# A change to a kernel

A Trainium2 kernel in raw Bass. Each change is traced through the code before it is run; then its result is given, and at the end why.

## The inputs

From the reference program:

~~~python
kernel_name = 'mk_gnn_preln_d2_gnn_r8_4e2f96'
~~~

The reference program's inputs, by name, type and shape:

~~~text
x: float32 [12500, 64]
src: int32 [400000]
dst: int32 [400000]
edge_attr_32: float32 [400000, 32]
L0_gnn_W1n: float32 [64, 128]
L0_gnn_b1n: float32 [128]
L0_gnn_W2n: float32 [128, 64]
L0_gnn_b2n: float32 [64]
L0_gnn_W1e: float32 [32, 64]
L0_gnn_b1e: float32 [64]
L0_gnn_W2e: float32 [64, 64]
L0_gnn_b2e: float32 [64]
L0_gnn_res_w: float32 [1]
L0_gnn_dp_scale: float32 [1]
L0_gnn_gamma: float32 [64]
L0_gnn_beta: float32 [64]
L1_gnn_W1: float32 [128, 64]
L1_gnn_b1: float32 [64]
L1_gnn_W2: float32 [64, 64]
L1_gnn_b2: float32 [64]
~~~

## The kernel

This version passes the check below. Parts that the changes do not touch are left out, as marked.

~~~python
from contextlib import ExitStack
import concourse.bass as bass
from concourse import mybir
F32 = mybir.dt.float32
BF16 = mybir.dt.bfloat16
I32 = mybir.dt.int32
U32 = mybir.dt.uint32
ALU = mybir.AluOpType
ACT = mybir.ActivationFunctionType
AX_X = mybir.AxisListType.X
P = 128
SC = 512
J = SC // P
NP = 125
CH = 20
GB = 4
EPS = 1e-5
SLOPE = 0.1
ROUND = 12582912.0
BIG = 3.3895313892515355e38
FLT_MAX = 3.4028234663852886e38
def stream_sizes(n_edges):
    tiles = -(-n_edges // (2 * SC))
    return tiles, tiles * SC
def build(nc, x, src_streams, dst, attr_streams, W1n, b1n, W2n, b2n, W1e, b1e, W2e, b2e,
          res_w, dp_scale, gamma, beta, W1, b1, W2, b2, out):
    N, D = x.shape
    E = dst.shape[0]
    EA = W1e.shape[0]
    HN = W1n.shape[1]
    ST, SE = stream_sizes(E)
    SEAM = E - SE
    ROW1 = 1 - 2 * SEAM
    NC = N // NP
    NCH = NC // CH
    NG = NC // GB
    GPC = CH // GB
    HC = E // P
    HT = 2 * J
    H_LAST = HC - HT * (ST - 1)
    assert NC * NP == N and NC % CH == 0 and CH == 5 * GB and HC * P == E
    assert D == 64 and EA == 32 and HN == 128 and ST % 2 == 1 and ST >= 5 and 0 < H_LAST <= HT
    assert NC <= 128 and 2 * SE + N < 2 ** 24
    node_table = nc.dram_tensor("node_table", (N, D), F32, kind="Internal").ap()
    node_table1 = nc.dram_tensor("node_table1", (N, D), F32, kind="Internal").ap()
    scan_rows = nc.dram_tensor("scan_rows", (2 * SE, D), F32, kind="Internal").ap()
    scan_rows1 = nc.dram_tensor("scan_rows1", (2 * SE, D), F32, kind="Internal").ap()
    first_rows = nc.dram_tensor("first_rows", (2 * SE + N, D), F32, kind="Internal").ap()
    same_row = nc.dram_tensor("same_row", (E,), BF16, kind="Internal").ap()
    with ExitStack() as ctx:
        ctx.enter_context(nc.allow_non_contiguous_dma(reason="columns of constants"))
        def sb(name, shape, dt=F32):
            return ctx.enter_context(nc.sbuf_tensor(name, shape, dt))
        def sem(name):
            return ctx.enter_context(nc.semaphore(name))
        def sems(name, n=2):
            return [sem(f"{name}_{i}") for i in range(n)]
        psum = ctx.enter_context(nc.psum_tensor("psum", [P, 8, SC], F32))
        bank = [psum[:, i, :] for i in range(8)]
        x_sb = sb("x_sb", [NP, NC * D])
        h_sb = sb("h_sb", [NP, NC * D])
        agg_sb = sb("agg_sb", [NP, NC * D])
        first_sb = sb("first_sb", [P, NC * D])
        sq_sb = sb("sq_sb", [NP, CH * D])
        stat_sum = sb("stat_sum", [NP, CH])
        stat_sd = sb("stat_sd", [NP, CH])
        hT_sb = [sb(f"hT_sb{i}", [P, 2 * NP]) for i in range(2)]
        hid_n_sb = [sb(f"hid_n_sb{i}", [P, GB * NP]) for i in range(2)]
# ... lines 69 to 93 left out
        before = sb("before", [NP, NP])
# ... lines 95 to 127 left out
        act_sb = sb("act_sb", [P, SC])
        const_in, dst_in, idx_in = sem("const_in"), sem("dst_in"), sem("idx_in")
        x_in = sems("x_in", NCH)
        pool_ready, dve_ready, weights_ready = sem("pool_ready"), sem("dve_ready"), sem("weights_ready")
        pool_step, pool_const = sem("pool_step"), sem("pool_const")
        prep_step, same_stored = sem("prep_step"), sem("same_stored")
        n0_dve, n0_act = sem("n0_dve"), sem("n0_act")
        n0_tp, n0_hT, n0_mm1, n0_lin, n0_hid, n0_mm2, n0_xt = [sem("n0_" + s) for s in ("tp", "hT", "mm1", "lin", "hid", "mm2", "xt")]
        table_stored, table1_stored = sem("table_stored"), sem("table1_stored")
        idx_ready = sem("idx_ready")
        attr_in, seg_in, got_in, stored = sems("attr_in"), sems("seg_in"), sems("got_in"), sems("stored")
        zeroed = sem("zeroed")
        hid_lin = sem("hid_lin")
        hid_mm, hid_ready, e_mm, e_ready, mask_done = [sem(s) for s in ("hid_mm", "hid_ready", "e_mm", "e_ready", "mask_done")]
        xT_done, msg_done, run_done, back_done, rows_ready = [sem(s) for s in ("xT_done", "msg_done", "run_done", "back_done", "rows_ready")]
        hot_ready, hist_mm, hist_added = sem("hot_ready"), sem("hist_mm"), sem("hist_added")
        plan_step, before_mm, before_ready = sem("plan_step"), sem("before_mm"), sem("before_ready")
        seam_in, seam1_in = sem("seam_in"), sem("seam1_in")
        ext_in, ext1_in = sems("ext_in", NCH), sems("ext1_in", NCH)
        n1_dve, n1_act = sem("n1_dve"), sem("n1_act")
        n1_tp, n1_hT, n1_mm, n1_first, n1_src, n1_span = [sem("n1_" + s) for s in ("tp", "hT", "mm", "first", "src", "span")]
        scattered, held_row_ready, held_mm, held_init_ready = [sem(s) for s in ("scattered", "held_row_ready", "held_mm", "held_init_ready")]
        idx1_ready = sem("idx1_ready")
        seg1_in, held_rows_in, got1_in, stored1 = sems("seg1_in"), sems("held_rows_in"), sems("got1_in"), sems("stored1")
        m01_done, lim_done, aT_done, aT_ready, held_done = [sem(s) for s in ("m01_done", "lim_done", "aT_done", "aT_ready", "held_done")]
        bT_done, pre_done, act_done, m_mm, m_ready = [sem(s) for s in ("bT_done", "pre_done", "act_done", "m_mm", "m_ready")]
        run1_done, back1_done, rows1_ready = sem("run1_done"), sem("back1_done"), sem("rows1_ready")
        n2_dve, out_stored = sem("n2_dve"), sem("out_stored")
        K0D, K0A = 6, 3
        def since(count, first):
            return not isinstance(count, int) or count >= first
        def supertiles(eng, body):
            body(0, 0, 0)
            body(1, 0, 1)
            with eng.Fori(1, ST // 2) as i:
                body(i * 2, i, 0)
                body(i * 2 + 1, i, 1)
            body(ST - 1, ST // 2, 0, True)
        def blocks(t, c0, n=CH):
            return t[0:NP, c0 * D:(c0 + n) * D].rearrange("p (c d) -> p c d", d=D)
        def over_d(col, c0):
            return col[:, c0:c0 + CH].unsqueeze(2).broadcast_to((NP, CH, D))
        def over_c(row, n=CH):
            return row[:, :].unsqueeze(1).broadcast_to((NP, n, D))
        def edge_order(ps):
            return ps[:, :].rearrange("f (j p) -> f p j", j=J)
        def products(q):
            b = 2 + 2 * (q % 2)
            return psum[0:NP, b:b + 2, 0:4 * D].rearrange("p h (i w) -> p h i w", i=2)
        def by_half(t, q):
            return t[0:NP, q * GB * D:(q + 1) * GB * D].rearrange("p (i h d) -> p h i d", i=2, h=2)
        def node_view(table):
            return table.rearrange("(p c) d -> p (c d)", p=NP)
        def tile_rows(table, t):
            return table[bass.ds(t * (2 * SC), 2 * SC), :].rearrange("(p j) d -> p (j d)", p=P)
        block = ctx.enter_context(nc.Block())
        @block.sync
        def _(sp):
            for ch in range(NCH):
                cols = slice(ch * CH * D, (ch + 1) * CH * D)
                for a, b in ((0, 112), (112, NP)):
                    sp.dma_start(x_sb[a:b, cols], node_view(x)[a:b, cols]).then_inc(x_in[ch], 16)
            sp.wait_ge(dve_ready, 1)
            sp.dma_start(dst_sb, dst.rearrange("(p c) -> p c", p=P)).then_inc(dst_in, 16)
# ... lines 192 to 194 left out
            sp.dma_start(same_row.rearrange("(p c) -> p c", p=P), same_sb[:, :]).then_inc(same_stored, 16)
            for ch in range(NCH):
                sp.wait_ge(n0_xt, (ch + 1) * GPC)
                cols = slice(ch * CH * D, (ch + 1) * CH * D)
                for a, b in ((0, 112), (112, NP)):
                    sp.dma_start(node_view(node_table)[a:b, cols], agg_sb[a:b, cols]).then_inc(table_stored, 16)
            sp.wait_ge(same_stored, 16)
            sp.wait_ge(pool_const, 1)
            def load(t, u, k):
                if since(t, 2):
                    sp.wait_ge(hid_mm, t - 1)
                    sp.nop(nofuse=True)
                sp.dma_start(attr_sb[k][:, :], attr_streams[:, bass.ds(t * SC, SC)]).then_inc(attr_in[k], 16)
                if since(t, 2):
                    sp.wait_ge(mask_done, t - 1)
                    sp.nop(nofuse=True)
                for s in range(2):
                    sp.dma_start(seg_sb[k][s:s + 1, :], same_row[bass.ds(t * SC + s * SEAM, SC)].rearrange("(a n) -> a n", a=1)).then_inc(seg_in[k], 16)
            def store(t, u, k):
                sp.dma_start(tile_rows(first_rows, t), zeros[:, :]).then_inc(zeroed, 16)
                sp.wait_ge(rows_ready, t + 1)
                sp.nop(nofuse=True)
                sp.dma_start(tile_rows(scan_rows, t), rows_sb[k][:, :]).then_inc(stored[k], 16)
# ... lines 218 to 230 left out
            sp.dma_start(seam_row[:, :], scan_rows[2 * (SEAM - 1), :].partition_broadcast(NP)).then_inc(seam_in, 16)
            for ch in range(NCH):
                sp.wait_ge(n1_src, (ch + 1) * GPC)
                cols = slice(ch * CH * D, (ch + 1) * CH * D)
                for a, b in ((0, 112), (112, NP)):
                    sp.dma_start(node_view(node_table1)[a:b, cols], agg_sb[a:b, cols]).then_inc(table1_stored, 16)
            sp.wait_ge(scattered, NC * 16)
            def load1(t, u, k):
                if since(t, 2):
                    sp.wait_ge(lim_done, t - 1)
                    sp.nop(nofuse=True)
                for s in range(2):
                    sp.dma_start(seg_sb[k][s:s + 1, :], same_row[bass.ds(t * SC + s * SEAM, SC)].rearrange("(a n) -> a n", a=1)).then_inc(seg1_in[k], 16)
                if since(t, 2):
                    sp.wait_ge(aT_done, t - 1)
                    sp.nop(nofuse=True)
                sp.dma_start(held_in[k][:, :], tile_rows(first_rows, t)).then_inc(held_rows_in[k], 16)
            def store1(t, u, k):
                sp.wait_ge(rows1_ready, t + 1)
                sp.nop(nofuse=True)
                sp.dma_start(tile_rows(scan_rows1, t), rows_sb[k][:, :]).then_inc(stored1[k], 16)
# ... lines 252 to 264 left out
            sp.dma_start(seam_row1[:, :], scan_rows1[2 * (SEAM - 1), :].partition_broadcast(NP)).then_inc(seam1_in, 16)
            for ch in range(NCH):
                sp.wait_ge(n2_dve, (ch + 1) * K2D)
                cols = slice(ch * CH * D, (ch + 1) * CH * D)
                for a, b in ((0, 112), (112, NP)):
                    sp.dma_start(node_view(out)[a:b, cols], h_sb[a:b, cols]).then_inc(out_stored, 16)
            sp.wait_ge(out_stored, 32 * NCH)
        @block.gpsimd
        def _(pool):
            pool.memset(ident[:, :], 0.0).then_inc(pool_step, 1)
            pool.memset(before[:, :], 1.0).then_inc(pool_step, 1)
            pool.memset(sel01[:, :, :], 0.0).then_inc(pool_step, 1)
            pool.memset(sel_lim[:, :, :], 0.0).then_inc(pool_step, 1)
            pool.iota(iota_i[:, :], [[1, P]], base=0, channel_multiplier=0).then_inc(pool_step, 1)
            pool.iota(node_id_i[:, :], [[1, NC]], base=0, channel_multiplier=NC).then_inc(pool_step, 1)
            pool.wait_ge(pool_step, 4)
            pool.affine_select(out=ident[:, :], in_=ident[:, :], compare_op=ALU.not_equal, fill=1.0, base=0,
                               pattern=[[-1, P]], channel_multiplier=1).then_inc(pool_ready, 1)
            pool.affine_select(out=before[:, :], in_=before[:, :], compare_op=ALU.is_gt, fill=0.0, base=0,
                               pattern=[[1, NP]], channel_multiplier=-1).then_inc(pool_ready, 1)
            pool.affine_select(out=sel01[:, :, :], in_=sel01[:, :, :], compare_op=ALU.not_equal, fill=0.5, base=0,
                               pattern=[[-1, 2], [0, D]], channel_multiplier=1).then_inc(pool_step, 1)
            pool.wait_ge(pool_step, 7)
            pool.affine_select(out=sel01[:, :, :], in_=sel01[:, :, :], compare_op=ALU.not_equal, fill=0.5, base=-2,
                               pattern=[[0, 2], [0, D]], channel_multiplier=1).then_inc(pool_ready, 1)
            pool.affine_select(out=sel_lim[:, :, :], in_=sel_lim[:, :, :], compare_op=ALU.not_equal, fill=BIG, base=0,
                               pattern=[[-1, 2], [0, D]], channel_multiplier=1).then_inc(pool_ready, 1)
            pool.memset(zeros[:, :], 0.0).then_inc(pool_const, 1)
            pool.wait_ge(table_stored, 32 * NCH)
            def gather(table, ready, used, landed, t, k):
                pool.wait_ge(ready, t + 1)
                if since(t, 2):
                    pool.wait_ge(used, t - 1)
                pool.nop(nofuse=True)
                for j in range(J):
                    for s in range(2):
                        pool.indirect_dma_start(
                            got_sb[k][:, (2 * j + s) * D:(2 * j + s + 1) * D], None, table,
                            bass.IndirectOffsetOnAxis(ap=idx_sb[k][:, s * J + j:s * J + j + 1].bitcast(U32), axis=0)
                        ).then_inc(landed[k], 16)
            supertiles(pool, lambda t, u, k, last=False: gather(node_table, idx_ready, xT_done, got_in, t, k))
            pool.wait_ge(plan_step, LAST_IDX_STEP)
            pool.wait_ge(stored[0], 16 * (ST // 2 + 1))
            pool.wait_ge(stored[1], 16 * (ST // 2))
            pool.wait_ge(table_stored, 32 * NCH)
            for c in range(NC):
                pool.indirect_dma_start(agg_sb[:, c * D:(c + 1) * D], None, scan_rows,
                                        bass.IndirectOffsetOnAxis(ap=last_idx[:, c:c + 1].bitcast(U32), axis=0)
                                        ).then_inc(ext_in[c // CH], 16)
            pool.wait_ge(zeroed, 16 * ST)
            pool.wait_ge(plan_step, PLAN_STEPS)
            for c in range(NC):
                pool.wait_ge(n1_first, c // GB + 1)
                pool.indirect_dma_start(first_rows, bass.IndirectOffsetOnAxis(ap=first_idx[:, c:c + 1].bitcast(U32), axis=0),
                                        first_sb[0:NP, c * D:(c + 1) * D], None).then_inc(scattered, 16)
            pool.wait_ge(table1_stored, 32 * NCH)
            supertiles(pool, lambda t, u, k, last=False: gather(node_table1, idx1_ready, bT_done, got1_in, t, k))
            pool.wait_ge(stored1[0], 16 * (ST // 2 + 1))
            pool.wait_ge(stored1[1], 16 * (ST // 2))
            for c in range(NC):
                pool.indirect_dma_start(agg_sb[:, c * D:(c + 1) * D], None, scan_rows1,
                                        bass.IndirectOffsetOnAxis(ap=last_idx[:, c:c + 1].bitcast(U32), axis=0)
                                        ).then_inc(ext1_in[c // CH], 16)
        @block.scalar
        def _(act):
            def const(dst_ap, src_ap):
                act.dma_start(dst_ap, src_ap).then_inc(const_in, 16)
            def column(v):
                return v.rearrange("(n a) -> n a", a=1)
# ... lines 334 to 337 left out
            const(b2n_row[:, :], b2n.partition_broadcast(NP))
            act.wait_ge(dve_ready, 2)
            for s in range(2):
                const(W1e_sb[s * EA:(s + 1) * EA, s * D:(s + 1) * D], W1e)
                const(W2e_sb[s * D:(s + 1) * D, s * D:(s + 1) * D], W2e)
                const(b1e_sb[s * D:(s + 1) * D, :], column(b1e))
                const(b2e_sb[s * D:(s + 1) * D, :], column(b2e))
                const(W2_sb[s * D:(s + 1) * D, s * D:(s + 1) * D], W2)
                const(b2_sb[s * D:(s + 1) * D, :], column(b2))
                const(Wab_sb[s * D:(s + 1) * D, 0:D], W1[0:D, :])
            for s in range(2):
                const(Wab_sb[s * D:(s + 1) * D, D:2 * D], W1[D:2 * D, :])
            const(b1_row[:, :], b1.partition_broadcast(NP))
            const(gamma_row[:, :], gamma.partition_broadcast(NP))
            const(beta_row[:, :], beta.partition_broadcast(NP))
            const(scales[:, 0:1], res_w.partition_broadcast(NP))
            const(scales[:, 1:2], dp_scale.partition_broadcast(NP))
            def squares(ch, dve_sem, d0, act_sem):
                act.wait_ge(dve_sem, d0 + 3)
                act.activation(blocks(sq_sb, 0), blocks(h_sb, ch * CH), ACT.Square).then_inc(act_sem, 1)
            def deviation(dve_sem, d0, act_sem):
                act.wait_ge(dve_sem, d0 + 4)
                act.activation(stat_sd[:, :], stat_sum[:, :], ACT.Sqrt, bias=eps_sb[0:NP, :], scale=1.0 / D).then_inc(act_sem, 1)
            def relu_chunk(ch, dve_sem, d0, act_sem):
                act.wait_ge(dve_sem, d0 + 6)
                act.activation(blocks(h_sb, ch * CH), blocks(h_sb, ch * CH), ACT.Relu).then_inc(act_sem, 1)
            def hT_copy(q, tp, mm, hT):
                act.wait_ge(tp, q + 1)
                if q >= 2:
                    act.wait_ge(mm, q - 1)
                act.activation(hT_sb[q % 2][:, :], bank[q % 2][:, 0:2 * NP], ACT.Copy).then_inc(hT, 1)
            def n0_group(q):
                hT_copy(q, n0_tp, n0_mm1, n0_hT)
                act.wait_ge(n0_mm1, q + 1)
                if q >= 2:
                    act.wait_ge(n0_mm2, q - 1)
                b = 2 + 2 * (q % 2)
                act.activation(hid_n_sb[q % 2][:, :].rearrange("h (e n) -> h e n", e=2), psum[:, b:b + 2, 0:2 * NP],
                               ACT.Identity, bias=b1n_sb[:, :]).then_inc(n0_lin, 1)
            act.wait_ge(dve_ready, 3)
            act.wait_ge(const_in, 16 * N_CONSTS)
            for ch in range(NCH + 1):
                for g in range(GPC):
                    if ch:
                        n0_group((ch - 1) * GPC + g)
                    if ch < NCH and g == 0:
                        squares(ch, n0_dve, K0D * ch, n0_act)
                    if ch < NCH and g == 1:
                        deviation(n0_dve, K0D * ch, n0_act)
                    if ch < NCH and g == 2:
                        relu_chunk(ch, n0_dve, K0D * ch, n0_act)
            def rows_copy(t, u, k, back, store_sem, ready):
                act.wait_ge(back, t + 1)
                if since(u, 1):
                    act.wait_ge(store_sem[k], u * 16)
                act.activation(rows_sb[k][:, :], bank[6][:, :], ACT.Copy).then_inc(ready, 1)
            def edge_mlp(t):
                act.wait_ge(hid_mm, t + 1)
                if since(t, 1):
                    act.wait_ge(e_mm, t)
                act.activation(hid_sb[:, :], bank[0][:, :], ACT.Identity, bias=b1e_sb[:, :]).then_inc(hid_lin, 1)
                act.wait_ge(e_mm, t + 1)
                if since(t, 1):
                    act.wait_ge(msg_done, t)
                act.activation(eT_sb[:, :], bank[1][:, :], ACT.Identity, bias=b2e_sb[:, :]).then_inc(e_ready, 1)
            def layer0(t, u, k, last=False):
                if since(t, 1):
                    rows_copy(t - 1, u + k - 1, 1 - k, back_done, stored, rows_ready)
                if not last:
                    edge_mlp(t + 1)
            edge_mlp(0)
            supertiles(act, layer0)
            rows_copy(ST - 1, ST // 2, 0, back_done, stored, rows_ready)
            act.wait_ge(before_mm, 1)
            act.activation(before_sb[:, :], bank[7][0:NP, 0:1], ACT.Copy).then_inc(before_ready, 1)
            def n1_source(q):
                act.wait_ge(n1_first, q + 1)
                act.activation(by_half(agg_sb, q), products(q)[:, :, :, D:2 * D], ACT.Copy).then_inc(n1_src, 1)
            for ch in range(NCH + 1):
                d0 = K1D * ch
                for g in range(GPC):
                    if ch:
                        q = (ch - 1) * GPC + g
                        hT_copy(q, n1_tp, n1_mm, n1_hT)
                        if q:
                            n1_source(q - 1)
                    if ch < NCH and g == 0:
                        squares(ch, n1_dve, d0 + N1_LN0, n1_act)
                    if ch < NCH and g == 1:
                        deviation(n1_dve, d0 + N1_LN0, n1_act)
                    if ch < NCH and g == 2:
                        squares(ch, n1_dve, d0 + N1_LN1, n1_act)
                    if ch < NCH and g == 3:
                        deviation(n1_dve, d0 + N1_LN1, n1_act)
                    if ch < NCH and g == 4:
                        relu_chunk(ch, n1_dve, d0 + N1_LN1, n1_act)
            n1_source(NG - 1)
            act.wait_ge(n1_span, 1)
            act.wait_ge(dve_ready, 4)
            act.activation(held_row[0:1, D:P], bank[7][0:1, 0:D], ACT.Copy).then_inc(held_row_ready, 1)
            act.wait_ge(held_mm, 1)
            act.activation(held_init[:, :], bank[5][:, 0:1], ACT.Copy).then_inc(held_init_ready, 1)
            def a_copy(t):
                act.wait_ge(aT_done, t + 1)
                if since(t, 1):
                    act.wait_ge(held_done, t)
                act.activation(aT_sb[:, :].rearrange("f (p j) -> f p j", j=J), edge_order(bank[4]), ACT.Copy).then_inc(aT_ready, 1)
            def layer1(t, u, k, last=False):
                act.wait_ge(pre_done, t + 1)
                if since(t, 1):
                    act.wait_ge(m_mm, t)
                act.activation(act_sb[:, :], pre_sb[:, :], ACT.Relu).then_inc(act_done, 1)
                if since(t, 1):
                    rows_copy(t - 1, u + k - 1, 1 - k, back1_done, stored1, rows1_ready)
                if not last:
                    a_copy(t + 1)
                act.wait_ge(m_mm, t + 1)
                if since(t, 1):
                    act.wait_ge(run1_done, t)
                act.activation(msg_sb[:, :], bank[5][:, :], ACT.Identity, bias=b2_sb[:, :]).then_inc(m_ready, 1)
            a_copy(0)
            supertiles(act, layer1)
            rows_copy(ST - 1, ST // 2, 0, back1_done, stored1, rows1_ready)
        @block.tensor
        def _(pe):
            pe.wait_ge(pool_ready, 4)
            pe.wait_ge(const_in, 16 * N_CONSTS)
            pe.wait_ge(weights_ready, 1)
            def transposes(q, h_ready, h_count, hT, tp):
                pe.wait_ge(h_ready, h_count)
                if q >= 2:
                    pe.wait_ge(hT, q - 1)
                for i in range(2):
                    c = q * GB + 2 * i
                    last = pe.transpose(bank[q % 2][:, i * NP:(i + 1) * NP], h_sb[:, c * D:(c + 2) * D], ident[0:NP, 0:NP])
                last.then_inc(tp, 1)
            def n0_first(q):
                pe.wait_ge(n0_hT, q + 1)
                if q >= 2:
                    pe.wait_ge(n0_lin, q - 1)
                for half in range(2):
                    last = pe.matmul(bank[2 + 2 * (q % 2) + half][:, 0:2 * NP], W1n_sb[half * D:(half + 1) * D, :],
                                     hT_sb[q % 2][half * D:(half + 1) * D, :], start=True, stop=True)
                last.then_inc(n0_mm1, 1)
            def n0_second(q):
                pe.wait_ge(n0_hid, q + 1)
                if q >= 2:
                    pe.wait_ge(n0_xt, q - 1)
                for c in range(GB):
                    at = (c % 2) * 2 * NP + (c // 2) * NP
                    last = pe.matmul(bank[6 + q % 2][0:NP, c * D:(c + 1) * D], hid_n_sb[q % 2][:, at:at + NP], W2n_sb[:, :],
                                     start=True, stop=True)
                last.then_inc(n0_mm2, 1)
            for q in range(NG + 2):
                if q < NG:
                    transposes(q, n0_act, K0A * (q // GPC + 1), n0_hT, n0_tp)
                if 0 < q <= NG:
                    n0_first(q - 1)
# ... lines 496 to 499 left out
            def mask(sel, b, k):
                return pe.matmul(bank[b][:, :], sel[:, :, :].rearrange("r s d -> r (s d)"), seg_sb[k][:, :], start=True, stop=True)
            def transpose_rows(b, rows):
                for j in range(J):
                    last = pe.transpose(bank[b][:, j * P:(j + 1) * P], rows(j), ident[:, :])
                return last
            def gathered(k):
                return lambda j: got_sb[k][:, j * P:(j + 1) * P]
            def scanned(k):
                return lambda j: run_sb[k][:, :].rearrange("f (p j) -> f p j", j=J)[:, :, j]
            def histogram(t, n):
                pe.wait_ge(hot_ready, t * 2 + 2)
                if since(t, 1):
                    pe.wait_ge(hist_added, t)
                for c in range(n):
                    last = pe.matmul(bank[5][0:NP, 0:NC], hot_hi[:, c, :], hot_lo[:, c, :], start=(c == 0), stop=(c == n - 1))
                last.then_inc(hist_mm, 1)
            def edge_mlp(t, u, k):
                pe.wait_ge(attr_in[k], u * 16 + 16)
                if since(t, 1):
                    pe.wait_ge(hid_lin, t)
                pe.matmul(bank[0][:, :], W1e_sb[:, :], attr_sb[k][:, :], start=True, stop=True).then_inc(hid_mm, 1)
                pe.wait_ge(hid_ready, t + 1)
                if since(t, 1):
                    pe.wait_ge(e_ready, t)
                pe.matmul(bank[1][:, :], W2e_sb[:, :], hid_sb[:, :], start=True, stop=True).then_inc(e_mm, 1)
            def back(t, k, run, rows, done):
                pe.wait_ge(run, t + 1)
                if since(t, 1):
                    pe.wait_ge(rows, t)
                transpose_rows(6, scanned(k)).then_inc(done, 1)
# ... lines 531 to 551 left out
            def n1_products(q):
                pe.wait_ge(n1_hT, q + 1)
                if q >= 2:
                    pe.wait_ge(n1_first, q - 1)
                if q >= 2:
                    pe.wait_ge(n1_src, q - 1)
                for c in range(GB):
                    half = c % 2
                    last = pe.matmul(bank[2 + 2 * (q % 2) + half][0:NP, (c // 2) * 2 * D:(c // 2 + 1) * 2 * D],
                                     hT_sb[q % 2][half * D:(half + 1) * D, (c // 2) * NP:(c // 2 + 1) * NP],
                                     Wab_sb[half * D:(half + 1) * D, :], start=True, stop=True)
                last.then_inc(n1_mm, 1)
            def n1_seam(q):
                pe.wait_ge(n1_first, q + 1)
                for c in range(q * GB, (q + 1) * GB):
                    last = pe.matmul(bank[7][0:1, 0:D], span_plan[:, c:c + 1], first_sb[0:NP, c * D:(c + 1) * D],
                                     start=(c == 0), stop=(c == NC - 1))
                return last
            pe.wait_ge(plan_step, PLAN_STEPS)
            for q in range(NG + 2):
                if 0 < q <= NG and q % GPC == 0:
                    n1_products(q - 1)
                if q < NG:
                    transposes(q, n1_act, K1A * (q // GPC + 1), n1_hT, n1_tp)
                if 0 < q <= NG and q % GPC != 0:
                    n1_products(q - 1)
                if q > 1:
                    last = n1_seam(q - 2)
            last.then_inc(n1_span, 1)
            pe.wait_ge(held_row_ready, 1)
            pe.wait_ge(dve_ready, 4)
            pe.matmul(bank[5][:, 0:1], held_row[:, :], one_sb[:, :], start=True, stop=True).then_inc(held_mm, 1)
            pe.wait_ge(held_init_ready, 1)
            pe.wait_ge(n1_first, NG)
            pe.wait_ge(n1_src, NG)
            def held_part(t, u, k):
                pe.wait_ge(seg1_in[k], u * 32 + 32)
                if since(t, 1):
                    pe.wait_ge(held_done, t)
                mask(sel01, 0, k).then_inc(m01_done, 1)
                pe.wait_ge(held_rows_in[k], u * 16 + 16)
                if since(t, 1):
                    pe.wait_ge(aT_ready, t)
                transpose_rows(4, lambda j: held_in[k][:, j * P:(j + 1) * P]).then_inc(aT_done, 1)
            def layer1(t, u, k, last=False):
                pe.wait_ge(got1_in[k], u * (HT * 16) + HT * 16)
# ... lines 598 to 615 left out
        def _(dve):
            V = nc.vector
# ... lines 618 to 621 left out
            V.memset(W2_sb[:, :], 0.0).then_inc(dve_ready, 1)
            V.memset(eps_sb[:, :], EPS).then_inc(dve_ready, 1)
            V.memset(ones_plan, 1.0)
            V.memset(one_sb[:, :], 1.0)
            V.memset(held_row[:, :], 0.0)
            V.memset(counts[:, :], 0.0)
            for k in range(2):
                last = V.memset(seg_sb[k][:, :], 1.0)
            last.then_inc(dve_ready, 1)
            def norm_chunk(ch, src_blocks, dve_sem, act_sem, kd, d0, ka, a0, beside):
                hc = blocks(h_sb, ch * CH)
                D0, A0 = kd * ch + d0, ka * ch + a0
                V.tensor_reduce(stat_sum[:, :], src_blocks, AX_X, ALU.add).then_inc(dve_sem, 1)
                dve.wait_ge(dve_sem, D0 + 1)
                V.tensor_scalar(stat_sum[:, :], stat_sum[:, :], 1.0 / D, None, ALU.mult).then_inc(dve_sem, 1)
                dve.wait_ge(dve_sem, D0 + 2)
                V.tensor_tensor(hc, src_blocks, over_d(stat_sum, 0), ALU.subtract).then_inc(dve_sem, 1)
                beside()
                dve.wait_ge(act_sem, A0 + 1)
                V.tensor_reduce(stat_sum[:, :], blocks(sq_sb, 0), AX_X, ALU.add).then_inc(dve_sem, 1)
                dve.wait_ge(act_sem, A0 + 2)
                V.reciprocal(stat_sd[:, :], stat_sd[:, :]).then_inc(dve_sem, 1)
                dve.wait_ge(dve_sem, D0 + 5)
                V.tensor_tensor(hc, hc, over_d(stat_sd, 0), ALU.mult).then_inc(dve_sem, 1)
            def leaky(t, ready):
                V.scalar_tensor_tensor(t[:, :], t[:, :], SLOPE, t[:, :], ALU.mult, ALU.max).then_inc(ready, 1)
            def n0_hidden(q):
                dve.wait_ge(n0_lin, q + 1)
                leaky(hid_n_sb[q % 2], n0_hid)
            def n0_rows(q):
                dve.wait_ge(n0_mm2, q + 1)
                V.tensor_tensor(blocks(agg_sb, q * GB, GB), bank[6 + q % 2][0:NP, 0:GB * D].rearrange("p (c d) -> p c d", d=D),
                                over_c(b2n_row, GB), ALU.add).then_inc(n0_xt, 1)
            def n0_group(ch, g):
                if ch:
                    q = (ch - 1) * GPC + g
                    n0_hidden(q)
                    if q:
                        n0_rows(q - 1)
            def prepare(n):
                if n == 0:
                    dve.wait_ge(const_in, 16 * N_CONSTS)
                    V.tensor_tensor(Wab_sb[:, 0:D], Wab_sb[:, 0:D], Wab_sb[:, D:2 * D], ALU.subtract).then_inc(weights_ready, 1)
                    dve.wait_ge(pool_step, 6)
                    V.tensor_copy(iota_b[:, :], iota_i[:, :])
                    dve.wait_ge(dst_in, 32)
                    V.tensor_tensor(same_sb[:, 1:HC], dst_sb[:, 1:HC], dst_sb[:, 0:HC - 1], ALU.is_equal)
                    V.tensor_tensor(same_sb[:, 0:1], dst_sb[:, 0:1], prev_sb[:, :], ALU.is_equal).then_inc(prep_step, 1)
                if n == 1:
                    dve.wait_ge(prep_step, 1)
                    V.tensor_scalar(same_sb[:, :], same_sb[:, :], 2.0, -1.0, ALU.mult, ALU.add).then_inc(prep_step, 1)
                    V.tensor_scalar(quot_sb, dst_sb, 1.0 / NC, -(NC - 1) / (2.0 * NC), ALU.mult, ALU.add).then_inc(prep_step, 1)
                    dve.wait_ge(prep_step, 3)
                    V.tensor_scalar(quot_sb, quot_sb, ROUND, ROUND, ALU.add, ALU.subtract).then_inc(prep_step, 1)
                    dve.wait_ge(prep_step, 4)
                    V.tensor_copy(hi_sb[:, :], quot_sb).then_inc(prep_step, 1)
                    V.scalar_tensor_tensor(lo_sb[:, :], quot_sb, -float(NC), dst_sb, ALU.mult, ALU.add).then_inc(prep_step, 1)
            for ch in range(NCH + 1):
                n0_group(ch, 0)
                if ch < NCH:
                    dve.wait_ge(x_in[ch], 32)
                    norm_chunk(ch, blocks(x_sb, ch * CH), n0_dve, n0_act, K0D, 0, K0A, 0, lambda: n0_group(ch, 1))
                else:
                    n0_group(ch, 1)
                for g in range(2, GPC):
                    n0_group(ch, g)
                    if g == 3 and ch < NCH:
                        prepare(ch)
            n0_rows(NG - 1)
            dve.wait_ge(idx_in, 16)
            def copy_idx(t, k, ready):
                V.tensor_copy(idx_sb[k][:, :], idx_all[:, bass.ds(t * HT, HT)]).then_inc(ready, 1)
            copy_idx(0, 0, idx_ready)
            copy_idx(1, 1, idx_ready)
            dve.wait_ge(prep_step, 6)
            def one_hot(out_t, col, t, n, width):
                V.tensor_tensor(out_t[:, 0:n, :], iota_b[:, 0:width].unsqueeze(1).broadcast_to((P, n, width)),
                                col[:, bass.ds(t * HT, n)].unsqueeze(2).broadcast_to((P, n, width)), ALU.is_equal).then_inc(hot_ready, 1)
            def edge_hidden(t):
                dve.wait_ge(hid_lin, t + 1)
                leaky(hid_sb, hid_ready)
            def layer0(t, u, k, last=False):
                dve.wait_ge(xT_done, t + 1)
                dve.wait_ge(e_ready, t + 1)
                V.tensor_tensor(msg_sb[:, :].rearrange("f (p j) -> f p j", j=J), eT_sb[:, :].rearrange("f (p j) -> f p j", j=J),
                                edge_order(bank[2 + k]), ALU.mult).then_inc(msg_done, 1)
                copy_idx(t + 2, k, idx_ready)
                dve.wait_ge(mask_done, t + 1)
# ... lines 710 to 714 left out
                start = run_sb[1 - k][:, SC - 1:SC] if since(t, 1) else 0.0
                V.tensor_tensor_scan(run_sb[k][:, :], bank[4][:, :], msg_sb[:, :], start, ALU.mult, ALU.add).then_inc(run_done, 1)
                if not last:
                    edge_hidden(t + 1)
# ... lines 719 to 724 left out
                if since(t, 1):
                    dve.wait_ge(hist_added, t)
                V.tensor_tensor(counts[:, :], counts[:, :], bank[5][0:NP, 0:NC], ALU.add).then_inc(hist_added, 1)
            edge_hidden(0)
            supertiles(dve, layer0)
            steps = [0]
            def step(ins):
                steps[0] += 1
                ins.then_inc(plan_step, 1)
                dve.wait_ge(plan_step, steps[0])
            dve.wait_ge(hist_added, ST)
            step(V.tensor_reduce(row_sum[:, :], counts[:, :], AX_X, ALU.add))
            dve.wait_ge(before_ready, 1)
            step(V.tensor_tensor_scan(ends_plan, ones_plan, counts[:, :], before_sb[:, :], ALU.mult, ALU.add))
            step(V.tensor_scalar(in1_plan, ends_plan, float(SEAM + 1), float(ROW1), ALU.is_ge, ALU.mult))
            step(V.tensor_scalar(t0_plan, ends_plan, 2.0, -2.0, ALU.mult, ALU.add))
            step(V.tensor_tensor(t0_plan, t0_plan, in1_plan, ALU.add))
            step(V.tensor_scalar(last_idx[:, :], t0_plan, 0.0, None, ALU.max))
            assert steps[0] == LAST_IDX_STEP
            step(V.tensor_scalar(any_plan, counts[:, :], 1.0, None, ALU.min))
            step(V.tensor_tensor(starts_plan, ends_plan, counts[:, :], ALU.subtract))
            step(V.tensor_scalar(t0_plan, starts_plan, float(SEAM), float(ROW1), ALU.is_ge, ALU.mult))
            step(V.scalar_tensor_tensor(t0_plan, starts_plan, 2.0, t0_plan, ALU.mult, ALU.add))
            step(V.tensor_scalar(t1_plan, node_id_i[:, :], float(2 * SE), None, ALU.add))
            step(V.tensor_tensor(t0_plan, t0_plan, t1_plan, ALU.subtract))
            step(V.tensor_tensor(t0_plan, t0_plan, any_plan, ALU.mult))
            step(V.tensor_tensor(first_idx[:, :], t0_plan, t1_plan, ALU.add))
            step(V.tensor_scalar(t0_plan, starts_plan, float(SEAM), None, ALU.is_lt))
            step(V.tensor_scalar(t1_plan, ends_plan, float(SEAM), None, ALU.is_gt))
            step(V.tensor_tensor(span_plan, t0_plan, t1_plan, ALU.mult))
            step(V.tensor_scalar(low_plan, span_plan, -1.0, BIG, ALU.add, ALU.mult))
            step(V.tensor_scalar(coef_plan, any_plan, scales[:, 0:1], scales[:, 1:2], ALU.mult, ALU.mult))
            assert steps[0] == PLAN_STEPS
            def n1_group(ch, g):
                if ch:
                    n1_firsts((ch - 1) * GPC + g)
            def n1_firsts(q):
                dve.wait_ge(n1_mm, q + 1)
                V.tensor_tensor(by_half(first_sb, q), products(q)[:, :, :, 0:D],
                                b1_row[:, :].unsqueeze(1).unsqueeze(1).broadcast_to((NP, 2, 2, D)), ALU.add).then_inc(n1_first, 1)
            dve.wait_ge(seam_in, 16)
            for ch in range(NCH + 1):
                if ch < NCH:
                    c0 = ch * CH
                    n1_count = [K1D * ch]
                    def link(ins):
                        n1_count[0] += 1
                        ins.then_inc(n1_dve, 1)
                        dve.wait_ge(n1_dve, n1_count[0])
                    ag, hc, xc = blocks(agg_sb, c0), blocks(h_sb, c0), blocks(x_sb, c0)
                    link(V.tensor_tensor(blocks(sq_sb, 0), over_d(span_plan, c0), over_c(seam_row), ALU.mult))
                    dve.wait_ge(ext_in[ch], CH * 16)
                    link(V.tensor_tensor(ag, ag, blocks(sq_sb, 0), ALU.add))
                    link(V.tensor_tensor(ag, ag, over_d(coef_plan, c0), ALU.mult))
                    link(V.tensor_tensor(ag, ag, hc, ALU.add))
                    n1_group(ch, 0)
                    norm_chunk(ch, ag, n1_dve, n1_act, K1D, N1_LN0, K1A, 0, lambda: n1_group(ch, 1))
                    dve.wait_ge(n1_dve, K1D * ch + N1_LN0 + 6)
                    n1_count[0] += 6
                    link(V.tensor_tensor(hc, hc, over_c(gamma_row), ALU.mult))
                    n1_group(ch, 2)
                    link(V.tensor_tensor(hc, hc, over_c(beta_row), ALU.add))
                    link(V.tensor_tensor(xc, xc, hc, ALU.add))
                    norm_chunk(ch, xc, n1_dve, n1_act, K1D, N1_LN1, K1A, 2, lambda: n1_group(ch, 3))
                    n1_group(ch, 4)
                    n1_count[0] += 6
                    assert n1_count[0] == K1D * (ch + 1)
                else:
                    for g in range(GPC):
                        n1_group(ch, g)
            copy_idx(0, 0, idx1_ready)
            copy_idx(1, 1, idx1_ready)
            dve.wait_ge(held_init_ready, 1)
            def hold(t, k):
                dve.wait_ge(aT_ready, t + 1)
                dve.wait_ge(m01_done, t + 1)
                if since(t, 2):
                    dve.wait_ge(pre_done, t - 1)
                if since(t, 1):
                    dve.wait_ge(held_done, t)
                start = held_sb[1 - k][:, SC - 1:SC] if since(t, 1) else held_init[:, :]
                V.tensor_tensor_scan(held_sb[k][:, :], bank[0][:, :], aT_sb[:, :], start, ALU.mult, ALU.add).then_inc(held_done, 1)
            def layer1(t, u, k, last=False):
                dve.wait_ge(bT_done, t + 1)
# ... lines 809 to 811 left out
                V.tensor_tensor(pre_sb[:, :].rearrange("f (p j) -> f p j", j=J), held_sb[k][:, :].rearrange("f (p j) -> f p j", j=J),
                                edge_order(bank[2 + k]), ALU.add).then_inc(pre_done, 1)
                copy_idx(t + 2, k, idx1_ready)
                if not last:
# ... lines 816 to 826 left out
            dve.wait_ge(seam1_in, 16)
            for ch in range(NCH):
                c0 = ch * CH
                n2_count = [K2D * ch]
                def link2(ins):
                    n2_count[0] += 1
                    ins.then_inc(n2_dve, 1)
                    dve.wait_ge(n2_dve, n2_count[0])
                ag, hc, xc, sq = blocks(agg_sb, c0), blocks(h_sb, c0), blocks(x_sb, c0), blocks(sq_sb, 0)
                link2(V.tensor_tensor(sq, over_d(span_plan, c0), over_c(seam_row1), ALU.mult))
                link2(V.tensor_tensor(sq, sq, over_d(low_plan, c0), ALU.add))
                link2(V.memset(hc, 0.0))
                dve.wait_ge(ext1_in[ch], CH * 16)
                link2(V.tensor_tensor(ag, ag, sq, ALU.max))
                link2(V.tensor_scalar(sq, ag, FLT_MAX, None, ALU.is_le))
                link2(V.scalar_tensor_tensor(sq, ag, -FLT_MAX, sq, ALU.is_ge, ALU.mult))
                link2(V.tensor_tensor(sq, sq, over_d(any_plan, c0), ALU.mult))
                link2(V.copy_predicated(hc, sq.bitcast(U32), ag))
                link2(V.tensor_tensor(hc, hc, xc, ALU.add))
                assert n2_count[0] == K2D * (ch + 1)
N_CONSTS = 26
LAST_IDX_STEP = 6
PLAN_STEPS = 19
N1_LN0, N1_LN1 = 4, 13
K1D, K1A = 19, 5
K2D = 9
def kernel(**inputs):
    import numpy as _np
    import concourse.bacc as _bacc
    from concourse import mybir as _mybir
    from concourse.bass_utils import run_bass_kernel_spmd as _run
    src, dst, attr = (_np.asarray(inputs[n]) for n in ("src", "dst", "edge_attr_32"))
    n_edges = dst.shape[0]
    tiles, length = stream_sizes(n_edges)
    seam = n_edges - length
    src_streams = _np.stack([src[:length], src[seam:]]).reshape(2, tiles, P, J).transpose(2, 1, 0, 3).reshape(P, -1)
    attr_streams = _np.concatenate([attr[:length].T, attr[seam:].T])
    host = {"x": inputs["x"], "src_streams": src_streams, "dst": dst, "attr_streams": attr_streams}
    for name in ("W1n", "b1n", "W2n", "b2n", "W1e", "b1e", "W2e", "b2e", "res_w", "dp_scale", "gamma", "beta"):
        host[name] = inputs["L0_gnn_" + name]
    for name in ("W1", "b1", "W2", "b2"):
        host[name] = inputs["L1_gnn_" + name]
    nc = _bacc.Bacc("TRN2", target_bir_lowering=False, num_devices=1)
    arrays, args = {}, []
    for name, a in host.items():
        a = _np.ascontiguousarray(a)
        arrays[f"in_{name}"] = a
        args.append(nc.dram_tensor(f"in_{name}", a.shape, _mybir.dt.from_np(a.dtype), kind="ExternalInput").ap())
    shape = _np.asarray(inputs["x"]).shape
    result = nc.dram_tensor("result", shape, _mybir.dt.float32, kind="ExternalOutput").ap()
    build(nc, *args, result)
    return _run(nc, [arrays], core_ids=[0]).results[0]["result"]
~~~

## The check

Each version is built for the chip and then run in the instruction-level simulator with its race detector on. The run must end, and the outputs must be finite and agree with the reference within bounds. A version can fail by a data race, a semaphore race, a deadlock, NaN or inf, wrong values, a read of memory that it has not written, or a refusal by the build. The simulator fills memory that was never written with NaN and refuses most reads of bytes that still belong to an earlier tile.

## Change 1, to the kernel above

~~~diff
--- before.py
+++ after.py
@@ -153,7 +153,7 @@
         bT_done, pre_done, act_done, m_mm, m_ready = [sem(s) for s in ("bT_done", "pre_done", "act_done", "m_mm", "m_ready")]
         run1_done, back1_done, rows1_ready = sem("run1_done"), sem("back1_done"), sem("rows1_ready")
         n2_dve, out_stored = sem("n2_dve"), sem("out_stored")
-        K0D, K0A = 6, 3
+        K0D, K0A = 7, 2
         def since(count, first):
             return not isinstance(count, int) or count >= first
         def supertiles(eng, body):
@@ -352,14 +352,11 @@
             const(beta_row[:, :], beta.partition_broadcast(NP))
             const(scales[:, 0:1], res_w.partition_broadcast(NP))
             const(scales[:, 1:2], dp_scale.partition_broadcast(NP))
-            def squares(ch, dve_sem, d0, act_sem):
-                act.wait_ge(dve_sem, d0 + 3)
-                act.activation(blocks(sq_sb, 0), blocks(h_sb, ch * CH), ACT.Square).then_inc(act_sem, 1)
             def deviation(dve_sem, d0, act_sem):
-                act.wait_ge(dve_sem, d0 + 4)
+                act.wait_ge(dve_sem, d0 + 5)
                 act.activation(stat_sd[:, :], stat_sum[:, :], ACT.Sqrt, bias=eps_sb[0:NP, :], scale=1.0 / D).then_inc(act_sem, 1)
             def relu_chunk(ch, dve_sem, d0, act_sem):
-                act.wait_ge(dve_sem, d0 + 6)
+                act.wait_ge(dve_sem, d0 + 7)
                 act.activation(blocks(h_sb, ch * CH), blocks(h_sb, ch * CH), ACT.Relu).then_inc(act_sem, 1)
             def hT_copy(q, tp, mm, hT):
                 act.wait_ge(tp, q + 1)
@@ -375,17 +372,16 @@
                 act.activation(hid_n_sb[q % 2][:, :].rearrange("h (e n) -> h e n", e=2), psum[:, b:b + 2, 0:2 * NP],
                                ACT.Identity, bias=b1n_sb[:, :]).then_inc(n0_lin, 1)
             act.wait_ge(dve_ready, 3)
-            act.wait_ge(const_in, 16 * N_CONSTS)
-            for ch in range(NCH + 1):
+            for step in range(NCH + 2):
+                if step == 2:
+                    act.wait_ge(const_in, 16 * N_CONSTS)
                 for g in range(GPC):
-                    if ch:
-                        n0_group((ch - 1) * GPC + g)
-                    if ch < NCH and g == 0:
-                        squares(ch, n0_dve, K0D * ch, n0_act)
-                    if ch < NCH and g == 1:
-                        deviation(n0_dve, K0D * ch, n0_act)
-                    if ch < NCH and g == 2:
-                        relu_chunk(ch, n0_dve, K0D * ch, n0_act)
+                    if step >= 2:
+                        n0_group((step - 2) * GPC + g)
+                    if step < NCH and g == 1:
+                        deviation(n0_dve, K0D * step, n0_act)
+                    if step < NCH and g == 2:
+                        relu_chunk(step, n0_dve, K0D * step, n0_act)
             def rows_copy(t, u, k, back, store_sem, ready):
                 act.wait_ge(back, t + 1)
                 if since(u, 1):
@@ -421,12 +417,8 @@
                         hT_copy(q, n1_tp, n1_mm, n1_hT)
                         if q:
                             n1_source(q - 1)
-                    if ch < NCH and g == 0:
-                        squares(ch, n1_dve, d0 + N1_LN0, n1_act)
                     if ch < NCH and g == 1:
                         deviation(n1_dve, d0 + N1_LN0, n1_act)
-                    if ch < NCH and g == 2:
-                        squares(ch, n1_dve, d0 + N1_LN1, n1_act)
                     if ch < NCH and g == 3:
                         deviation(n1_dve, d0 + N1_LN1, n1_act)
                     if ch < NCH and g == 4:
@@ -636,12 +628,14 @@
                 V.tensor_scalar(stat_sum[:, :], stat_sum[:, :], 1.0 / D, None, ALU.mult).then_inc(dve_sem, 1)
                 dve.wait_ge(dve_sem, D0 + 2)
                 V.tensor_tensor(hc, src_blocks, over_d(stat_sum, 0), ALU.subtract).then_inc(dve_sem, 1)
+                dve.wait_ge(dve_sem, D0 + 3)
+                V.tensor_tensor(blocks(sq_sb, 0), hc, hc, ALU.mult).then_inc(dve_sem, 1)
                 beside()
+                dve.wait_ge(dve_sem, D0 + 4)
+                V.tensor_reduce(stat_sum[:, :], blocks(sq_sb, 0), AX_X, ALU.add).then_inc(dve_sem, 1)
                 dve.wait_ge(act_sem, A0 + 1)
-                V.tensor_reduce(stat_sum[:, :], blocks(sq_sb, 0), AX_X, ALU.add).then_inc(dve_sem, 1)
-                dve.wait_ge(act_sem, A0 + 2)
                 V.reciprocal(stat_sd[:, :], stat_sd[:, :]).then_inc(dve_sem, 1)
-                dve.wait_ge(dve_sem, D0 + 5)
+                dve.wait_ge(dve_sem, D0 + 6)
                 V.tensor_tensor(hc, hc, over_d(stat_sd, 0), ALU.mult).then_inc(dve_sem, 1)
             def leaky(t, ready):
                 V.scalar_tensor_tensor(t[:, :], t[:, :], SLOPE, t[:, :], ALU.mult, ALU.max).then_inc(ready, 1)
@@ -652,9 +646,9 @@
                 dve.wait_ge(n0_mm2, q + 1)
                 V.tensor_tensor(blocks(agg_sb, q * GB, GB), bank[6 + q % 2][0:NP, 0:GB * D].rearrange("p (c d) -> p c d", d=D),
                                 over_c(b2n_row, GB), ALU.add).then_inc(n0_xt, 1)
-            def n0_group(ch, g):
-                if ch:
-                    q = (ch - 1) * GPC + g
+            def n0_group(step, g):
+                if step >= 2:
+                    q = (step - 2) * GPC + g
                     n0_hidden(q)
                     if q:
                         n0_rows(q - 1)
@@ -676,17 +670,17 @@
                     dve.wait_ge(prep_step, 4)
                     V.tensor_copy(hi_sb[:, :], quot_sb).then_inc(prep_step, 1)
                     V.scalar_tensor_tensor(lo_sb[:, :], quot_sb, -float(NC), dst_sb, ALU.mult, ALU.add).then_inc(prep_step, 1)
-            for ch in range(NCH + 1):
-                n0_group(ch, 0)
-                if ch < NCH:
-                    dve.wait_ge(x_in[ch], 32)
-                    norm_chunk(ch, blocks(x_sb, ch * CH), n0_dve, n0_act, K0D, 0, K0A, 0, lambda: n0_group(ch, 1))
+            for step in range(NCH + 2):
+                n0_group(step, 0)
+                if step < NCH:
+                    dve.wait_ge(x_in[step], 32)
+                    norm_chunk(step, blocks(x_sb, step * CH), n0_dve, n0_act, K0D, 0, K0A, 0, lambda: n0_group(step, 1))
                 else:
-                    n0_group(ch, 1)
+                    n0_group(step, 1)
                 for g in range(2, GPC):
-                    n0_group(ch, g)
-                    if g == 3 and ch < NCH:
-                        prepare(ch)
+                    n0_group(step, g)
+                    if g == 3 and step >= 2:
+                        prepare(step - 2)
             n0_rows(NG - 1)
             dve.wait_ge(idx_in, 16)
             def copy_idx(t, k, ready):
@@ -779,15 +773,15 @@
                     link(V.tensor_tensor(ag, ag, hc, ALU.add))
                     n1_group(ch, 0)
                     norm_chunk(ch, ag, n1_dve, n1_act, K1D, N1_LN0, K1A, 0, lambda: n1_group(ch, 1))
-                    dve.wait_ge(n1_dve, K1D * ch + N1_LN0 + 6)
-                    n1_count[0] += 6
+                    dve.wait_ge(n1_dve, K1D * ch + N1_LN0 + 7)
+                    n1_count[0] += 7
                     link(V.tensor_tensor(hc, hc, over_c(gamma_row), ALU.mult))
                     n1_group(ch, 2)
                     link(V.tensor_tensor(hc, hc, over_c(beta_row), ALU.add))
                     link(V.tensor_tensor(xc, xc, hc, ALU.add))
-                    norm_chunk(ch, xc, n1_dve, n1_act, K1D, N1_LN1, K1A, 2, lambda: n1_group(ch, 3))
+                    norm_chunk(ch, xc, n1_dve, n1_act, K1D, N1_LN1, K1A, 1, lambda: n1_group(ch, 3))
                     n1_group(ch, 4)
-                    n1_count[0] += 6
+                    n1_count[0] += 7
                     assert n1_count[0] == K1D * (ch + 1)
                 else:
                     for g in range(GPC):
@@ -847,8 +841,8 @@
 N_CONSTS = 26
 LAST_IDX_STEP = 6
 PLAN_STEPS = 19
-N1_LN0, N1_LN1 = 4, 13
-K1D, K1A = 19, 5
+N1_LN0, N1_LN1 = 4, 14
+K1D, K1A = 21, 3
 K2D = 9
 def kernel(**inputs):
     import numpy as _np
~~~

### Trace

1. The diff, hunk by hunk.
- `K0D, K0A = 7, 2`: counts per chunk for `n0_dve` and `n0_act`.
- ScalarE: `squares` removed with its `d0 + 3` wait; `deviation` waits `d0 + 5`; `relu_chunk` waits `d0 + 7`.
- ScalarE n0 loop: `NCH + 2` steps, with `n0_group` two steps behind its chunk; the `const_in` wait moves to `step == 2`.
- ScalarE n1 loop: two `squares` calls removed.
- `norm_chunk`: a VectorE `tensor_tensor(blocks(sq_sb, 0), hc, hc, ALU.mult)` is added; the reduction waits `D0 + 4`, the reciprocal `A0 + 1`, the last multiply `D0 + 6`.
- VectorE `n0_group`: acts from `step >= 2`, with `q = (step - 2) * GPC + g`.
- VectorE n0 loop: `NCH + 2` steps; `prepare(step - 2)` at `g == 3` when `step >= 2`.
- n1: `+ 7` twice, ScalarE base 2 becomes 1.
- Constants: `N1_LN1 = 14`, `K1D, K1A = 21, 3`.

2. Counts in `norm_chunk`. VectorE increments run: sum 1, mean 2, subtract 3, square 4, sum of squares 5, reciprocal 6, multiply 7. `deviation` at `d0 + 5` follows the sum of squares, and `relu_chunk` at `d0 + 7` follows the multiply. ScalarE gives two increments per n0 chunk, deviation and relu, so `K0A = 2` and `A0 + 1` names the deviation. For chunk 1 of n0 the base is 7 and the deviation waits for 12; `A0 + 1` is 3, reached only after chunk 0's relu made 2. The counts agree.

3. Counts in n1. Four links, 7, three links, 7 gives 21 = `K1D`; the second norm starts at 4 + 7 + 3 = 14 = `N1_LN1`. ScalarE gives deviation, deviation, relu = 3 = `K1A`, and the second deviation is the increment after base 1. TensorE waits `K1A * (q // GPC + 1)`, i.e. 3 for the first chunk, which is the relu. The assertion `n1_count[0] == K1D * (ch + 1)` holds.

4. The new square. Does it read `hc` before the subtract has landed? `dve.wait_ge(dve_sem, D0 + 3)` stands in front; the Trainium skill's VectorE page says back-to-back program order does not make such a read safe, so this wait is the one that matters. Does the reduction read stale `sq_sb`? `D0 + 4` closes that. Both inputs start at partition 0, in SBUF, as fp32, which is legal. Overwriting `sq_sb` in the next chunk follows the `D0 + 6` wait, past the reduction that read it.

5. `stat_sum` and `stat_sd` across engines. The next chunk's first reduction overwrites `stat_sum`, which the deviation reads on ScalarE; `dve.wait_ge(act_sem, A0 + 1)` precedes it. The next deviation overwrites `stat_sd`, read by the final multiply; ScalarE's `d0 + 7` in `relu_chunk` comes earlier in its stream.

6. The moved `const_in` wait on ScalarE. Steps 0 and 1 read only `eps_sb`, `h_sb` and the statistics. `eps_sb` is covered by `act.wait_ge(dve_ready, 3)`. `b1n_sb` is first read by `n0_group(0)` at step 2, after the wait. That is closed.

7. On VectorE, `b2n_row` was formerly read after `prepare(0)` had waited for `const_in`. Now `n0_rows(0)` would run at step 2, `g == 1`, before `prepare(0)` at `g == 3`. Its `n0_mm2` wait depends on TensorE, which starts with `pe.wait_ge(const_in, 16 * N_CONSTS)`. The data would therefore be ordered. The reordering itself raises another question: what else does `prepare(0)` supply?

8. `prepare(0)` holds `V.tensor_tensor(Wab_sb[:, 0:D], ...).then_inc(weights_ready, 1)`, the only printed increment of `weights_ready`. TensorE opens with `pe.wait_ge(pool_ready, 4)`, `pe.wait_ge(const_in, 16 * N_CONSTS)`, `pe.wait_ge(weights_ready, 1)`, and only then issues its first transpose. Formerly `prepare(0)` ran at `ch == 0`, `g == 3`, before any `n0_hidden`.

9. VectorE by hand now.
- Step 0: `n0_group(0, 0)` is empty; the norm of chunk 0 runs; groups 1 to 4 are empty; at `g == 3`, `step >= 2` is false, so no `prepare`.
- Step 1: the same for chunk 1, with no `prepare`. `weights_ready` is 0.
- Step 2: `n0_group(2, 0)` gives q = 0 and calls `n0_hidden(0)`, whose first line is `dve.wait_ge(n0_lin, 1)`. `prepare(0)` lies later in this same step, at `g == 3`.

10. Who raises `n0_lin` to 1? ScalarE at step 2 calls `n0_group(0)`; `hT_copy` waits `act.wait_ge(tp, 1)` on `n0_tp`. Who raises `n0_tp`? TensorE's `transposes(0, ...)`, behind `pe.wait_ge(weights_ready, 1)`. Who raises that? VectorE's `prepare(0)`, behind `n0_lin >= 1`. The ring is VectorE on `n0_lin`, ScalarE on `n0_tp`, TensorE on `weights_ready`, VectorE.

11. Could a printed path break the ring? Each VectorE wait sits in its own instruction stream ahead of `prepare(0)`, and that queue is strict FIFO by the Trainium skill's PSUM page. The omitted VectorE lines 618 to 621 sit among the `dve_ready` memsets, before the constants are awaited; the subtract of `Wab_sb` is printed only in `prepare`. An unseen increment is not assumed.

12. The remaining places. With `step - 2` from 0 to `NCH - 1`, both `prepare(0)` and `prepare(1)` would be called once if reached. SyncE's table stores wait on `n0_xt` and GpSimd's gathers on `table_stored`, so both also starve. layer0 and layer1 are partly left out and untouched by the diff.

13. Weighing. The squares move and every recount close cleanly. The ring in step 10 depends on no timing: the two norms of steps 0 and 1 should finish, then three engines should stand still for ever. No race or value fault is met earlier. The forecast is a deadlock at VectorE step 2, group 0.

Verdict before the run: it deadlocks (chance of passing: 3 in 100).

### Result

The version deadlocked.

~~~text
DeadlockException: Deadlock detected!
simulate(): machine quiescent with 22 timeline(s) still parked — deadlock:
  core 0 I-1684: parked on SemWait { wait: SyncWait { sync_type: semaphore, id: 117, ant_name: Some("n0_tp"), wait_mode: sem_ge_imm, wait_value: Some(1), wait_reg: None }, receive_overhead_ns: 8 }
  core 0 I-2146: parked on SemWait { wait: SyncWait { sync_type: semaphore, id: 110, ant_name: Some("weights_ready"), wait_mode: sem_ge_imm, wait_value: Some(1), wait_reg: None }, receive_overhead_ns: 12 }
  core 0 I-3288: parked on SemWait { wait: SyncWait { sync_type: semaphore, id: 120, ant_name: Some("n0_lin"), wait_mode: sem_ge_imm, wait_value: Some(1), wait_reg: None }, receive_overhead_ns: 7 }
[cut]
~~~

## Trying a fix

Steps 8 to 10 found this ring: I-3288 is VectorE on `n0_lin` 1, I-1684 ScalarE on `n0_tp` 1, I-2146 TensorE on `weights_ready` 1. The rest of the message is cut. `prepare(0)` must precede group 0; step 1 still leaves both norms ahead of its constants wait.

~~~diff
--- before.py
+++ after.py
@@ -680,6 +680,6 @@
                 for g in range(2, GPC):
                     n0_group(step, g)
-                    if g == 3 and step >= 2:
-                        prepare(step - 2)
+                    if g == 3 and 1 <= step <= NCH:
+                        prepare(step - 1)
             n0_rows(NG - 1)
             dve.wait_ge(idx_in, 16)
~~~

`prepare(0)` now runs in step 1 after the norm of chunk 1, so `weights_ready` rises before VectorE first waits on `n0_lin`. `prepare(1)` runs in step 2 after groups 0 to 3, the same place among the groups as in the passing kernel. Every count stays as traced. The small risk left is a left-out buffer view or wait that dislikes the longer distance between norms and groups, or a fault the ring hid. Chance of passing: 92 in 100.

The patched version passed the check.

The pass confirms that an earlier `prepare(0)` breaks the ring and that no second fault lay behind it in the simulator; the patched version was not run on a chip. The patch cures the fault. It gives up the two-step lag of `prepare` only: the norms of chunks 0 and 1 still precede the constants wait on VectorE. TensorE's `weights_ready` wait could perhaps move instead to just before the loop with `n1_products`, which reads `Wab_sb`. It rests on no left-out TensorE line before that loop reading `Wab_sb`.

## Why change 1 failed

The deciding rule comes from the code: each engine runs its own stream in order, and each wait in this ring can be met only after the next wait in the ring has been met. The passing kernel has the same TensorE wait. It was protected because `prepare(ch)` ran at `ch == 0`, `g == 3`, before `n0_hidden(0)` at `ch == 1`. A chip would hang too (not run): the Trainium skill's page on debugging hangs lists an unsatisfiable set of semaphore waits as a usual cause.

The trace in hindsight. The forecast was right. Steps 8 to 10 decided it, and they hold. Step 11 places left-out lines 618 to 621 before the constants are awaited, as the printed order shows; what they hold is not printed, and the step declines to build on it. The deadlock shows that no unseen increment reached `weights_ready`. The recounts hold: 7 and 2 per n0 chunk; 4 + 7 + 3 + 7 = 21 and 3 per n1 chunk. The patched version's pass, with those counts, the VectorE square and the moved ScalarE wait unchanged, bears out the conclusions of steps 2 to 6 for the simulator. The reason that step 5 gives for `stat_sd` does not cover the second norm of an n1 chunk, because no `relu_chunk` stands between the two deviations there. That overwrite is ordered by the second deviation's own wait: it asks for count 14 + 5 = 19 within the chunk, and VectorE waits for the first norm's multiply at count 4 + 7 = 11 before it goes on. In step 7 the order of the constants now also follows from `prepare(0)`, which again comes before `n0_rows(0)`.

To carry over. When work is moved later in an engine's stream, check which semaphores that work raises. Follow each to its waiter, and see whether the same engine now waits earlier on something that waiter must produce.
